# A change to a kernel

A Trainium2 kernel in raw Bass for eight cores. Each change is traced through the code before it is run; then its result is given, and at the end why.

## The inputs

From the reference program:

~~~python
kernel_name = 'mk_sandwich_d1_jaxref_1024_3c224f'
def setup_inputs(seed: int = 0):
    np.random.seed(seed)
    _w = jnp.asarray
    def _L0_attn_setup():
        import jax, jax.numpy as jnp
        import numpy as np
        D_MODEL = 1024
        NUM_HEADS = 16
        D_K = D_MODEL // NUM_HEADS
        key = jax.random.key(seed)
        ks = jax.random.split(key, 9)
        s = 1.0 / np.sqrt(D_MODEL)
        x = jax.random.normal(ks[0], (2, 2048, D_MODEL), dtype=jnp.float32)
        Wq = jax.random.uniform(ks[1], (D_MODEL, D_MODEL), jnp.float32, -s, s)
        bq = jax.random.uniform(ks[2], (D_MODEL,), jnp.float32, -s, s)
        Wk = jax.random.uniform(ks[3], (D_MODEL, D_MODEL), jnp.float32, -s, s)
        bk = jax.random.uniform(ks[4], (D_MODEL,), jnp.float32, -s, s)
        Wv = jax.random.uniform(ks[5], (D_MODEL, D_MODEL), jnp.float32, -s, s)
        bv = jax.random.uniform(ks[6], (D_MODEL,), jnp.float32, -s, s)
        Wo = jax.random.uniform(ks[7], (D_MODEL, D_MODEL), jnp.float32, -s, s)
        bo = jax.random.uniform(ks[8], (D_MODEL,), jnp.float32, -s, s)
        return {'x': x, 'Wq': Wq, 'bq': bq, 'Wk': Wk, 'bk': bk, 'Wv': Wv, 'bv': bv, 'Wo': Wo, 'bo': bo}
    _L0_attn_in = _L0_attn_setup()
    def _L0_ffn_setup():
        import jax, jax.numpy as jnp
        import numpy as np
        DIM = 1024
        HIDDEN = 3072
        SCALE = 1.0 / 127.0
        def _dequant(w_int, dtype):
            return w_int.astype(dtype) * jnp.asarray(SCALE, dtype)
        key = jax.random.key(seed)
        k_x, k_g, k_u, k_d = jax.random.split(key, 4)
        x = jax.random.normal(k_x, (4, 2048, DIM), dtype=jnp.float32)
        w_gate = jax.random.randint(k_g, (HIDDEN, DIM), -127, 128, dtype=jnp.int32)
        w_up = jax.random.randint(k_u, (HIDDEN, DIM), -127, 128, dtype=jnp.int32)
        w_down = jax.random.randint(k_d, (DIM, HIDDEN), -127, 128, dtype=jnp.int32)
        return {'x': x, 'w_gate': w_gate, 'w_up': w_up, 'w_down': w_down}
    _L0_ffn_in = _L0_ffn_setup()
    _d = {
        "L0_attn_x": _L0_attn_in["x"],
        "L0_attn_Wq": _L0_attn_in["Wq"],
        "L0_attn_bq": _L0_attn_in["bq"],
        "L0_attn_Wk": _L0_attn_in["Wk"],
        "L0_attn_bk": _L0_attn_in["bk"],
        "L0_attn_Wv": _L0_attn_in["Wv"],
        "L0_attn_bv": _L0_attn_in["bv"],
        "L0_attn_Wo": _L0_attn_in["Wo"],
        "L0_attn_bo": _L0_attn_in["bo"],
        "L0_ffn_w_gate": _L0_ffn_in["w_gate"],
        "L0_ffn_w_up": _L0_ffn_in["w_up"],
        "L0_ffn_w_down": _L0_ffn_in["w_down"],
    }
    _x0 = _d["L0_attn_x"]
    _d["L0_attn_x"] = jax.random.normal(jax.random.fold_in(jax.random.key(seed), 1), (32, 2048, 1024), dtype=_x0.dtype)
    del _x0
    return _d
~~~

## The kernel

This version passes the check below. Parts that the changes do not touch are left out, as marked.

~~~python
import contextlib
import numpy as np
import concourse.bass as bass
import concourse.mybir as mybir
from concourse.bass_utils import run_bass_kernel_spmd
F32 = mybir.dt.float32
BF16 = mybir.dt.bfloat16
I32 = mybir.dt.int32
AF = mybir.ActivationFunctionType
ALU = mybir.AluOpType
D = 1024
S = 2048
NSEQ = 4
FF = 3072
EPS = 1e-5
QSC = 1.0 / 127.0
NPAIR = 8
NHC = FF // 128
RING = 5
NST = 6
VW = 132
OW = 66
KVW = 2048 + 512 + 16 * VW
NGAP = 128
class Plan:
    def __init__(self, nseq):
        self.nblk = 4 * nseq
        self.items = []
        self.bank = {}
        self.bank_was = {}
        self.bank_now = {}
        self.lnb = {}
        self.lnb_was = {}
        self.lnb_now = {}
        self.of = {}
        self.of_was = {}
        self.of_now = {}
        self.st = {}
        self.st_was = {}
        self.st_now = {}
        self.ring_key = []
        self.ring_no = {}
        self.ring_was = {}
        self.ring_slot = {}
        self.stores_at = {}
        self.res_at = {}
        self.cast_step = {}
        self.nk = 0
        self.nv = 0
        self.kno = {}
        self.vno = {}
    def add(self, *item):
        self.items.append(item)
        return item
    def take_bank(self, item, b):
        self.bank[item] = b
        self.bank_was[item] = self.bank_now.get(b)
        self.bank_now[b] = item
    def take_st(self, item):
        k = len(self.st) % NST
        self.st[item] = k
        self.st_was[item] = self.st_now.get(k)
        self.st_now[k] = item
def resident(kind, blk):
    return kind in "kvq" and blk <= 4
def make_plan(nseq):
    p = Plan(nseq)
    nblk = p.nblk
    npairs = nblk * NPAIR
    fill = {"banks": [6, 7, 4, 5, 0, 1, 2, 3], "i": 0}
    open_bank = [None]
    def next_bank():
        b = fill["banks"][fill["i"] % len(fill["banks"])]
        fill["i"] += 1
        return next_bank() if b == open_bank[0] else b
    tasks = []
    def pump(n):
        for _ in range(n):
            if not tasks:
                return
            task = tasks.pop(0)
            if next(task["gen"], None) is None:
                task["done"] = True
            else:
                tasks.insert(min(1, len(tasks)), task)
    def start_task(gen):
        task = {"gen": gen, "done": False}
        tasks.append(task)
        return task
    def advance(task):
        made = next(task["gen"], None)
        if made is None:
            task["done"] = True
            tasks.remove(task)
        return made != 0
    def ensure(task):
        while not task["done"]:
            assert advance(task), "a task waits for a tile that is still held"
    units_left = {}
    ring = {"loaded": 0, "free": [(sl, None) for sl in range(RING)], "uses": [0] * RING}
    def load_units():
        while ring["loaded"] < len(p.ring_key) and ring["free"]:
            n = ring["loaded"]
            sl, p.ring_was[n] = ring["free"].pop(0)
            ring["uses"][sl] += 1
            p.ring_slot[n] = (sl, ring["uses"][sl])
            p.add("ring", n)
            ring["loaded"] += 1
    last_res = [None]
    def unit_done(key, item):
        if resident(key[0], key[1]):
            last_res[0] = item
            return
        assert p.ring_no[key] < ring["loaded"], "a unit is used before it is loaded"
        units_left[key] -= 1
        if units_left[key] == 0:
            ring["free"].append((p.ring_slot[p.ring_no[key]][0], item))
            load_units()
    lnb_held = [False] * 3
    lnb_sets = {1: [0, 1, 2], 3: [1, 2]}
    def lnb_free(which):
        free = [sl for sl in lnb_sets[which] if not lnb_held[sl]]
        return free[0] if free else None
    def lnb_take(item, sl):
        lnb_held[sl] = True
        p.lnb[item] = sl
        p.lnb_was[item] = p.lnb_now.get(sl)
    def lnb_give(sl, item):
        lnb_held[sl] = False
        p.lnb_now[sl] = item
    def xin_load(n):
        if n < 4 * nblk:
            p.add("xin", n)
    ln1_tasks = {}
    def ln1_task(blk, t4):
        n = 4 * blk + t4
        if t4 >= 2:
            ensure(ln1_tasks[blk][t4 - 2])
        p.take_st(p.add("ln1a", n))
        yield 1
        while lnb_free(1) is None or (t4 > 0 and not ln1_tasks[blk][t4 - 1]["done"]):
            yield 0
        lnb_take(("ln1b", n), lnb_free(1))
        p.add("ln1b", n)
        xin_load(n + 2)
    def ln1_start(blk):
        for t4 in range(4):
            ln1_tasks[blk][t4] = start_task(ln1_task(blk, t4))
    def tr1(blk, t4):
        def go():
            ensure(ln1_tasks[blk][t4])
            item = ("tr1", 4 * blk + t4)
            p.take_bank(item, next_bank())
            p.add(*item)
            lnb_give(p.lnb[("ln1b", 4 * blk + t4)], item)
        return go, ()
    def kq(kind, blk, oc):
        key = (kind, blk, oc // 2)
        def go():
            item = (kind, blk, oc)
            p.take_bank(item, next_bank())
            unit_done(key, item)
            p.kno[item] = p.nk
            p.nk += 1
            p.add(*item)
        return go, (key,)
    def v(blk, n, t4):
        keys = (("v", blk, 2 * n), ("v", blk, 2 * n + 1))
        def go():
            item = ("v", blk, n, t4)
            p.take_bank(item, next_bank())
            for key in keys:
                unit_done(key, item)
            p.vno[item] = p.nv
            p.nv += 1
            p.add(*item)
        return go, keys
    of_task = [None] * 3
    of_busy = [False] * 3
    of_n = [0]
    def of_take(who):
        sl = of_n[0] % 3
        of_n[0] += 1
        while of_busy[sl]:
            assert advance(of_task[sl]), "a norm cannot go on"
        of_busy[sl] = True
        p.of[who] = sl
        p.of_was[who] = p.of_now.get(sl)
    def of_give(who):
        of_busy[p.of[who]] = False
        p.of_now[p.of[who]] = who
    lno_tasks = {}
    def xr_load(n):
        if n < 4 * nblk:
            p.add("xr", n)
# ... lines 196 to 212 left out
    def o(blk, t4, n):
        keys = (("o", blk, 2 * n), ("o", blk, 2 * n + 1))
        def go():
            item = ("o", blk, t4, n)
            p.take_bank(item, next_bank())
            for key in keys:
                unit_done(key, item)
            who = ("o", 4 * blk + t4)
            if n == 0:
                of_take(who)
            p.add(*item)
            if n == 1:
                lno_tasks[4 * blk + t4] = start_task(lno_task(blk, t4))
                of_task[p.of[who]] = lno_tasks[4 * blk + t4]
        return go, keys
    def tr3(blk, t4):
        def go():
            n = 4 * blk + t4
            ensure(lno_tasks[n])
            p.take_bank(("tr3", n), next_bank())
            p.add("tr3", n)
            lnb_give(p.lnb[("lno4", n)], ("tr3", n))
        return go, ()
    def gu(blk, hc, which):
        key = ("g", blk, hc)
        def go():
            item = ("gu"[which], blk, hc)
            p.take_bank(item, next_bank())
            unit_done(key, item)
            p.add(*item)
        return go, (key,)
    fin_tasks = {}
    def fin_task(blk, t4):
        n = 4 * blk + t4
        p.take_st(p.add("fin1", n))
        yield 1
        p.add("fin2", n)
        of_give(("f", n))
        yield 1
        p.add("fin3", n)
# ... lines 253 to 255 left out
        def piece(n, third):
            def go():
                if third == 0:
                    state["b"] = next_bank()
                    p.take_bank(("d", n4, n), state["b"])
                    if n == 0:
                        if t4 >= 2:
                            ensure(fin_tasks[n4 - 2])
                        of_take(("f", n4))
                        p.add("xf", n4)
                open_bank[0] = state["b"] if third < 2 else None
                p.add("d", n4, n, third)
                if third == 2 and n == 1:
                    fin_tasks[n4] = start_task(fin_task(blk, t4))
                    of_task[p.of[("f", n4)]] = fin_tasks[n4]
            return go, ()
        return [piece(n, third) for n in range(2) for third in range(3)]
    def kv_load(P):
        if P < npairs:
            p.stores_at[P] = (p.nk, p.nv)
            p.add("kv", P)
    def tr_a(P):
        p.take_bank(("trA", P), next_bank())
        p.add("trA", P)
    def qk_step(i):
        p.add("qk", i)
    def pv_step(i):
        P = i // 8
        p.add("pv", i)
        if i % 8 == 7:
            kv_load(P + 2)
            p.add("epi", P)
    def t1_list(blk):
        ln1_tasks[blk] = [None] * 4
        return [tr1(blk, t4) for t4 in range(4)]
    def spread(into, extra, lo, hi):
        out = list(into)
        for k in reversed(range(len(extra))):
            out.insert(lo + (k + 1) * (hi - lo) // len(extra), extra[k])
        return out
    def k_list(blk):
        return [kq("k", blk, oc) for oc in range(8)]
    def q_list(blk):
        return [kq("q", blk, oc) for oc in range(8)]
    def v_list(blk):
        return [v(blk, n, t4) for n in range(2) for t4 in range(4)]
    def kv_list(blk):
        return [c for pair in zip(k_list(blk), v_list(blk)) for c in pair]
    pro = t1_list(0) + kv_list(0)
    for blk in range(1, 4):
        pro = spread(pro, t1_list(blk), len(pro) - 8, len(pro))
        if blk == 1:
            pro += q_list(0)
        pro += kv_list(blk)
    pro_end = q_list(1)
    phases = []
    for b in range(nblk):
        place = {}
        def lay(chunks, g0, g1):
            for k, c in enumerate(chunks):
                place.setdefault(g0 + k * (g1 - g0) // len(chunks), []).append(c)
        if b == 0:
            lay(t1_list(4), 2, 10)
            lay(k_list(4) + q_list(4) + v_list(4), 10, 80)
            lay(q_list(2) + q_list(3), 80, NGAP - 4)
        else:
            gus = [gu(b - 1, hc, which) for hc in range(NHC) for which in range(2)]
            ol = [[o(b - 1, t, n) for n in range(2)] for t in range(4)]
# ... lines 324 to 341 left out
                g = lay_at[24 + 2 * t] if b >= 2 else free[16 + 2 * t]
                place.setdefault(g, []).append(t3[t])
        if 5 <= b + 5 < nblk:
            lay(t1_list(b + 5), 104, NGAP)
        phases.append(place)
    last = nblk - 1
    post = []
# ... lines 349 to 355 left out
        for _, keys in chunks:
# ... lines 357 to 361 left out
                    p.ring_no[key] = len(p.ring_key)
                    p.ring_key.append(key)
                units_left[key] += 1
    xin_load(0)
    xin_load(1)
    for u in range(4):
        p.add("res", "k", u)
    ln1_start(0)
    for t4 in range(2):
        ensure(ln1_tasks[0][t4])
    p.add("vobias")
    for u in range(4):
        p.add("res", "v", u)
    for t4 in range(2):
        pro.pop(0)[0]()
        ensure(ln1_tasks[0][t4 + 2])
    for u in range(4):
        p.add("res", "q", u)
    for n, c in enumerate(pro):
        if n in (2, 30, 50):
            ln1_start(1 + (2, 30, 50).index(n))
        c[0]()
        pump(1)
    kv_load(0)
    kv_load(1)
    lnb_sets[1] = [0]
    if nblk > 4:
        ln1_start(4)
    for c in pro_end:
        c[0]()
        pump(1)
    parks = [("park", k, u) for k in "kvq" for u in range(4)]
    late_casts = ([("cast", "o", u) for u in range(4)] + [("cast", "g", u) for u in range(NHC)]
                  + [("castd", u) for u in range(12)])
    fill["banks"] = [6, 7]
    p.attn_was = [p.bank_now.get(b) for b in range(6)]
    late_tr = []
    qk_step(0)
    for b in range(nblk):
        for ss in range(64):
# ... lines 402 to 404 left out
            for part in range(2):
# ... lines 406 to 411 left out
                    load_units()
                    xr_load(0)
                    xr_load(1)
                if late_casts and (gap % 6 == 0 if b else gap < 4 or gap % 6 == 0):
                    item = late_casts.pop(0)
                    p.res_at[item] = last_res[0]
                    p.cast_step[item] = i
                    p.add(*item)
                if parks and gap % 8 == 6:
                    p.add(*parks.pop(0))
                if gap % 16 == 2 and i >= 8:
                    late_tr.append(i // 8 - 1)
# ... lines 424 to 438 left out
COUNTS = {
# ... lines 440 to 447 left out
def tally(items):
    now = {}
    at = {}
    for item in items:
        counts = COUNTS.get(item[0], {})
        if item[0] == "d" and item[3] == 2:
            counts = {"fill": 1, "aev": 1}
        for name, n in counts.items():
            now[name] = now.get(name, 0) + n
            at[(name, item)] = now[name]
    return at
class Waits:
    def __init__(self, e):
        self.e = e
        self.seen = {}
    def wait_ge(self, sem, value):
        if self.seen.get(sem.name, 0) < value:
            self.e.wait_ge(sem, value)
            self.seen[sem.name] = value
def build_program(nseq=NSEQ):
    nblk = 4 * nseq
    plan = make_plan(nseq)
    items = plan.items
    at = tally(items)
    nc = bass.Bass("TRN2", target_bir_lowering=False)
    dram = lambda n, shp, d, kind="Internal": nc.dram_tensor(n, shp, d, kind=kind).ap()
    X = dram("x", [nseq * S, D], F32, "ExternalInput")
    OUT = dram("out", [nseq * S, D], F32, "ExternalOutput")
    WSRC = {k: dram("w" + k, [4, 128, 2048], F32, "ExternalInput") for k in "kqvo"}
    WGU = dram("wgu", [NHC, 128, 2048], I32, "ExternalInput")
    WDN = dram("wdn", [128, NHC * D], I32, "ExternalInput")
    BKT = dram("bkt", [128, 8], F32, "ExternalInput")
    BQT = dram("bqt", [128, 8], F32, "ExternalInput")
    BV = dram("bv", [1, D], F32, "ExternalInput")
    BO = dram("bo", [1, D], F32, "ExternalInput")
    WBF = {k: dram("w" + k + "_bf", [4, 128, 2048], BF16) for k in "kqvo"}
    WBF["g"] = dram("wgu_bf", [NHC, 128, 2048], BF16)
    KD = dram("k_d", [nseq * NPAIR, 128, S], BF16)
    VD = dram("v_d", [nseq * NPAIR, 128, 16 * VW], BF16)
    QD = dram("q_d", [nblk * NPAIR, 128, 512], BF16)
    X1D = dram("x1_d", [nseq * S, D], F32)
    es = contextlib.ExitStack()
    sb = lambda n, shp, d: es.enter_context(nc.sbuf_tensor(n, shp, d)).ap()
    sem = lambda n: es.enter_context(nc.semaphore(n))
# ... lines 492 to 499 left out
    ln3_t = sb("ln3_t", [128, 8 * 512], BF16)
    kv_t = sb("kv_t", [128, 2 * KVW], BF16)
    xin = sb("xin", [128, 2 * D], F32)
    lnb = sb("lnb", [128, 3 * D], BF16)
    xr = sb("xr", [128, 2 * D], F32)
    xf = sb("xf", [128, 2 * D], F32)
    of_t = sb("of_t", [128, 3 * D], F32)
    kst = sb("kst", [128, 2 * 512], BF16)
    vst = sb("vst", [128, 2 * 4 * VW], BF16)
# ... lines 509 to 511 left out
    bkt = sb("bkt_s", [128, 8], F32)
    bqt = sb("bqt_s", [128, 8], F32)
# ... lines 514 to 521 left out
    ps = es.enter_context(nc.psum_tensor("ps", [128, 4096], F32)).ap()
    ps_bf = ps.bitcast(BF16)
    bank = lambda b: ps[:, 512 * b:512 * (b + 1)]
    s_iota = sem("iota_made")
    s_const = sem("constants_made")
    s_bk = sem("bk_loaded")
    s_bq = sem("bq_loaded")
    s_bv = sem("bv_loaded")
    s_bo = sem("bo_loaded")
    s_res = {(k, u): sem("res_%s%d" % (k, u)) for k in "kvq" for u in range(4)}
    s_cast = {(k, u): sem("cast_%s%d" % (k, u)) for k in "kvqo" for u in range(4)}
    s_cast.update({("g", u): sem("cast_g%d" % u) for u in range(NHC)})
    s_wd = [sem("wd_loaded%d" % u) for u in range(12)]
    s_ring = [sem("ring_loaded%d" % i) for i in range(RING)]
    s_xin = [sem("x_loaded%d" % i) for i in range(2)]
    s_xr = [sem("xr_loaded%d" % i) for i in range(2)]
    s_xf = [sem("xf_loaded%d" % i) for i in range(2)]
    s_kst = [sem("kq_stored%d" % i) for i in range(2)]
    s_vst = [sem("v_stored%d" % i) for i in range(2)]
    s_x1s = [sem("x1_stored%d" % i) for i in range(2)]
    s_out = [sem("out_stored%d" % i) for i in range(2)]
    s_kv = [sem("kv_loaded%d" % i) for i in range(2)]
    s_fill = sem("product_made")
# ... lines 545 to 553 left out
    s_ap = sem("norm_applied")
# ... lines 555 to 558 left out
    def wait_bank(w, item):
        was = plan.bank_was[item]
        if was is None:
            return
        if was[0] == "scores":
            w.wait_ge(s_exp, 128 * nblk - 1 + was[1])
        elif was[0] in dve_kinds:
            w.wait_ge(s_dev, at[("dev", was)])
        else:
            w.wait_ge(s_aev, at[("aev", was + (2,) if was[0] == "d" else was)])
    def wait_of(w, who):
        was = plan.of_was[who]
        if was is None:
            return
        if was[0] == "o":
            w.wait_ge(s_x1, at[("x1", ("lno2", was[1]))])
        else:
            w.wait_ge(s_fin, at[("fin", ("fin2", was[1]))])
    def wait_st(w, item):
        was = plan.st_was[item]
        if was is None:
            return
        if was[0] == "ln1a":
            w.wait_ge(s_ap, at[("ap", ("ln1b", was[1]))])
        elif was[0] == "lno1":
            w.wait_ge(s_pool, at[("pool", was)])
        elif was[0] == "lno3":
            w.wait_ge(s_ap, at[("ap", ("lno4", was[1]))])
        else:
            w.wait_ge(s_fin, at[("fin", ("fin3", was[1]))])
    def wait_unit(w, key):
        kind, blk, u = key
        if resident(kind, blk):
            w.wait_ge(s_res[(kind, u)], 16)
        else:
            sl, use = plan.ring_slot[plan.ring_no[key]]
            w.wait_ge(s_ring[sl], 16 * use)
    res_col = {"k": 0, "v": 4 * 2048, "q": 8 * 2048}
    def unit_ap(key):
        kind, blk, u = key
        if resident(kind, blk):
            c0 = res_col[kind] + u * 2048
            return wd_t[:, c0:c0 + 2048]
        s0 = plan.ring_slot[plan.ring_no[key]][0] * 2048
        return ring[:, s0:s0 + 2048]
    def ln1_fm(blk):
        if 1 <= blk <= 3:
            return h_t[:, (blk - 1) * 4096:blk * 4096]
        return ln1_t
    def of_ap(who):
        sl = plan.of[who]
        return of_t[:, sl * D:(sl + 1) * D]
    stat = lambda item: mv[:, 2 * plan.st[item]:2 * plan.st[item] + 2]
    mean_of = lambda item: mv[:, 2 * plan.st[item]:2 * plan.st[item] + 1]
    var_of = lambda item: mv[:, 2 * plan.st[item] + 1:2 * plan.st[item] + 2]
    ve_of = lambda item: rs[:, 2 * plan.st[item]:2 * plan.st[item] + 1]
    rstd_of = lambda item: rs[:, 2 * plan.st[item] + 1:2 * plan.st[item] + 2]
    half = lambda t, n: t[:, (n % 2) * D:(n % 2 + 1) * D]
    def sync_program(e):
        w = Waits(e)
        e.dma_start(out=bkt, in_=BKT).then_inc(s_bk, 16)
        e.dma_start(out=bqt, in_=BQT).then_inc(s_bq, 16)
        for item in items:
            kind = item[0]
            if kind == "xin":
                n = item[1]
                if n >= 2:
                    w.wait_ge(s_ap, at[("ap", ("ln1b", n - 2))])
                e.dma_start(out=half(xin, n), in_=X[128 * n:128 * n + 128, :]).then_inc(
                    s_xin[n % 2], 16)
            elif kind == "park":
                _, k, u = item
                c0 = res_col[k] + u * 2048
# ... lines 632 to 634 left out
            elif kind == "ring":
                n = item[1]
                k, _, u = plan.ring_key[n]
                if plan.ring_was[n] is not None:
                    w.wait_ge(s_fill, at[("fill", plan.ring_was[n])])
                w.wait_ge(s_cast[(k, u)], 16)
                sl = plan.ring_slot[n][0]
                e.dma_start(out=ring[:, sl * 2048:(sl + 1) * 2048], in_=WBF[k][u]).then_inc(
                    s_ring[sl], 16)
            elif kind in ("k", "q"):
                _, blk, oc = item
                sl = plan.kno[item] % 2
                if kind == "k":
                    g = blk % 4
                    dst = KD[(blk // 4) * NPAIR + oc][:, g * 512:(g + 1) * 512]
                else:
                    dst = QD[blk * NPAIR + oc]
                w.wait_ge(s_aev, at[("aev", item)])
                e.dma_start(out=dst, in_=kst[:, sl * 512:(sl + 1) * 512]).then_inc(
                    s_kst[sl], 16)
            elif kind == "v":
                _, blk, n, t4 = item
                sl = plan.vno[item] % 2
                kt = 4 * (blk % 4) + t4
                p0 = (blk // 4) * NPAIR + 4 * n
                dst = VD[p0:p0 + 4, :, kt * VW:(kt + 1) * VW].rearrange("j p c -> p j c")
                w.wait_ge(s_dev, at[("dev", item)])
                e.dma_start(out=dst, in_=vst[:, sl * 4 * VW:(sl + 1) * 4 * VW].rearrange(
                    "p (j c) -> p j c", c=VW)).then_inc(s_vst[sl], 16)
            elif kind == "kv":
                P = item[1]
# ... lines 666 to 668 left out
                src = (blk // 4) * NPAIR + pr
                if P >= 2:
                    w.wait_ge(s_pv, 16 * (P - 1))
                nk, nv = plan.stores_at[P]
                for j in range(2):
                    w.wait_ge(s_kst[j], 16 * ((nk + 1 - j) // 2))
                    w.wait_ge(s_vst[j], 16 * ((nv + 1 - j) // 2))
                e.dma_start(out=kv_t[:, base:base + 2048], in_=KD[src]).then_inc(s_kv[sl], 16)
                e.dma_start(out=kv_t[:, base + 2048:base + 2560],
                            in_=QD[P]).then_inc(s_kv[sl], 16)
                e.dma_start(out=kv_t[:, base + 2560:base + KVW],
                            in_=VD[src]).then_inc(s_kv[sl], 16)
            elif kind == "xr":
                n = item[1]
                if n >= 2:
                    w.wait_ge(s_x1s[n % 2], 16 * (n // 2))
                    w.wait_ge(s_ap, at[("ap", ("lno4", n - 2))])
                e.dma_start(out=half(xr, n), in_=X[128 * n:128 * n + 128, :]).then_inc(
                    s_xr[n % 2], 16)
            elif kind == "lno2":
                n = item[1]
                w.wait_ge(s_x1, at[("x1", item)])
                e.dma_start(out=X1D[128 * n:128 * n + 128, :], in_=half(xr, n)).then_inc(
                    s_x1s[n % 2], 16)
            elif kind == "xf":
                n = item[1]
                if n >= 2:
                    w.wait_ge(s_out[n % 2], 16 * (n // 2))
                w.wait_ge(s_x1s[n % 2], 16 * (n // 2 + 1))
                e.dma_start(out=half(xf, n), in_=X1D[128 * n:128 * n + 128, :]).then_inc(
                    s_xf[n % 2], 16)
            elif kind == "fin3":
                n = item[1]
                w.wait_ge(s_fin, at[("fin", item)])
                e.dma_start(out=OUT[128 * n:128 * n + 128, :], in_=half(xf, n)).then_inc(
                    s_out[n % 2], 16)
        for j in range(2):
            w.wait_ge(s_out[j], 16 * 2 * nblk)
    def tensor_program(e):
        w = Waits(e)
        def transposes(item, slot):
            b = plan.bank[item]
            for c in range(8):
                t = e.transpose(ps_bf[:, 1024 * b + 128 * c:1024 * b + 128 * (c + 1)],
                                lnb[:, slot * D + 128 * c:slot * D + 128 * (c + 1)], ident)
            t.then_inc(s_fill, 1)
        for item in items:
# ... lines 716 to 791 left out
            elif kind == "qk":
                i = item[1]
                P = i // 8
# ... lines 795 to 813 left out
            elif kind == "pv":
                i = item[1]
                P = i // 8
# ... lines 817 to 838 left out
            elif kind == "trA":
                P = item[1]
# ... lines 841 to 848 left out
    def scalar_program(e):
        w = Waits(e)
        for item in items:
            kind = item[0]
            if kind == "tr1":
# ... lines 854 to 859 left out
                elif blk > 4:
                    w.wait_ge(s_fill, at[("fill", ("q", blk - 1, 7))])
                    w.wait_ge(s_fill, at[("fill", ("v", blk - 1, 1, 3))])
                e.activation(
                    ln1_fm(blk).rearrange("p (c t) -> p c t", t=512)[:, :, 128 * t4:128 * t4 + 128],
                    ps_bf[:, 1024 * b:1024 * (b + 1)].rearrange("p (c t) -> p c t", t=128),
                    AF.Copy).then_inc(s_aev, 1)
            elif kind in ("k", "q"):
                oc = item[2]
                m = plan.kno[item]
                sl = m % 2
                w.wait_ge(s_fill, at[("fill", item)])
                w.wait_ge(s_bk, 16)
                w.wait_ge(s_bq, 16)
                if m >= 2:
                    w.wait_ge(s_kst[sl], 16 * (m // 2))
                e.activation(kst[:, sl * 512:(sl + 1) * 512], bank(plan.bank[item]), AF.Identity,
                             bias=(bkt if kind == "k" else bqt)[:, oc:oc + 1]).then_inc(s_aev, 1)
            elif kind == "g":
                _, blk, hc = item
                sl = hc % 2
                w.wait_ge(s_fill, at[("fill", item)])
                was = ("u", blk, hc - 2) if hc >= 2 else ("u", blk - 1, NHC - 2 + hc)
                if ("dev", was) in at:
# ... lines 884 to 902 left out
    def vector_program(e):
        w = Waits(e)
        def statistics(item, src):
            k = plan.st[item]
            wait_st(w, item)
            e.bn_stats(bst[:, 12 * k:12 * k + 6], src[:, 0:512])
            e.bn_stats(bst[:, 12 * k + 6:12 * k + 12], src[:, 512:1024]).then_inc(s_bn, 1)
            w.wait_ge(s_bn, at[("bn", item)] - 1)
            e.bn_aggr(stat(item), bst[:, 12 * k:12 * k + 12].rearrange(
                "p (g x) -> p g x", x=6)).then_inc(s_bn, 1)
        w.wait_ge(s_iota, 2)
        e.tensor_tensor(ident, iot_p, iot_c, ALU.is_equal).then_inc(s_const, 1)
        e.memset(nhalf, -0.5).then_inc(s_const, 1)
        e.memset(vst, 1.0).then_inc(s_const, 1)
        for item in items:
            kind = item[0]
            if kind == "ln1a":
                n = item[1]
                w.wait_ge(s_xin[n % 2], 16 * (n // 2 + 1))
                statistics(item, half(xin, n))
            elif kind == "ln1b":
                n = item[1]
                sl = plan.lnb[item]
                st = ("ln1a", n)
                w.wait_ge(s_pool, at[("pool", st)])
                if plan.lnb_was[item] is not None:
                    w.wait_ge(s_fill, at[("fill", plan.lnb_was[item])])
                e.tensor_scalar(lnb[:, sl * D:(sl + 1) * D], half(xin, n), mean_of(st),
                                rstd_of(st), ALU.subtract, ALU.mult).then_inc(s_ap, 1)
            elif kind == "v":
                n = item[2]
                m = plan.vno[item]
                sl = m % 2
                w.wait_ge(s_fill, at[("fill", item)])
                w.wait_ge(s_bv, 16)
                w.wait_ge(s_const, 3)
                if m >= 2:
                    w.wait_ge(s_vst[sl], 16 * (m // 2))
                heads = lambda a: a.rearrange("p (x c) -> p x c", c=64)
                dst = vst[:, sl * 4 * VW:(sl + 1) * 4 * VW].rearrange(
                    "p (x c) -> p x c", c=OW)[:, :, 0:64]
                e.tensor_tensor(dst, heads(bank(plan.bank[item])),
                                heads(bvb[:, n * 512:(n + 1) * 512]), ALU.add).then_inc(s_dev, 1)
            elif kind == "o":
                _, blk, t4, n = item
                who = ("o", 4 * blk + t4)
                w.wait_ge(s_fill, at[("fill", item)])
                w.wait_ge(s_bo, 16)
                wait_of(w, who)
# ... lines 952 to 977 left out
            elif kind == "tr3":
                n = item[1]
                blk, t4 = n // 4, n % 4
                b = plan.bank[item]
                w.wait_ge(s_fill, at[("fill", item)])
                if blk > 0:
                    w.wait_ge(s_fill, at[("fill", ("u", blk - 1, NHC - 1))])
                e.tensor_copy(
                    ln3_t.rearrange("p (c t) -> p c t", t=512)[:, :, 128 * t4:128 * t4 + 128],
                    ps_bf[:, 1024 * b:1024 * (b + 1)].rearrange(
                        "p (c t) -> p c t", t=128)).then_inc(s_dev, 1)
# ... lines 989 to 1007 left out
            elif kind == "epi":
                P = item[1]
# ... lines 1010 to 1022 left out
            elif kind == "trA":
                P = item[1]
# ... lines 1025 to 1048 left out
    def gpsimd_program(e):
        w = Waits(e)
        def rstd(item, scale, first):
            w.wait_ge(s_bn, at[("bn", item)])
            w.wait_ge(s_const, 2)
            e.tensor_scalar(ve_of(item), var_of(item), scale, EPS, ALU.mult,
                            ALU.add).then_inc(s_pool, 1)
            w.wait_ge(s_pool, first)
            e.tensor_tensor(rstd_of(item), ve_of(item), nhalf, ALU.pow).then_inc(s_pool, 1)
        e.iota(iot_p, [[0, 128]], channel_multiplier=1,
               allow_small_or_imprecise_dtypes=True).then_inc(s_iota, 1)
        e.iota(iot_c, [[1, 128]], channel_multiplier=0,
               allow_small_or_imprecise_dtypes=True).then_inc(s_iota, 1)
        for item in items:
            kind = item[0]
            if kind == "res":
                _, k, u = item
                c0 = res_col[k] + u * 2048
                e.dma_start(out=wd_t[:, c0:c0 + 2048], in_=WSRC[k][u]).then_inc(s_res[(k, u)], 16)
            elif kind == "vobias":
                e.dma_start(out=bvb, in_=BV.broadcast_to([128, D])).then_inc(s_bv, 16)
                e.dma_start(out=bob, in_=BO.broadcast_to([128, D])).then_inc(s_bo, 16)
            elif kind == "cast":
                _, k, u = item
                src = WGU[u] if k == "g" else WSRC[k][u]
                if plan.cast_step[item] > 0:
                    w.wait_ge(s_exp, 2 * plan.cast_step[item])
                e.dma_start(out=WBF[k][u], in_=src).then_inc(s_cast[(k, u)], 16)
            elif kind == "castd":
                u = item[1]
                w.wait_ge(s_exp, 2 * plan.cast_step[item])
                w.wait_ge(s_fill, at[("fill", plan.res_at[item])])
                for k in "kvq":
                    for i in range(4):
# ... lines 1083 to 1118 left out
    def col_units(w):
        return c(f(w).reshape(8, 128, 4, 2, 128).transpose(2, 1, 3, 0, 4).reshape(4, 128, 2048))
    def row_units(w):
        return c(f(w).reshape(2, 4, 128, 2, 512).transpose(3, 0, 2, 1, 4).reshape(4, 128, 2048))
# ... lines 1123 to 1130 left out
        bkt=c(f(bk).reshape(8, 128).T), bqt=c(f(bq).reshape(8, 128).T),
# ... lines 1132 to 1139 left out
_NC_CACHE = None
def kernel(L0_attn_x, L0_attn_Wq, L0_attn_bq, L0_attn_Wk, L0_attn_bk,
# ... lines 1142 to 1144 left out
    if _NC_CACHE is None:
        _NC_CACHE = build_program()
# ... lines 1147 to 1150 left out
    res = run_bass_kernel_spmd(nc, in_maps, core_ids=list(range(8)))
# ... lines 1152 to 1154 left out
~~~

## The check

Each version is built for the chip and then run in the instruction-level simulator with its race detector on. The run must end, and the outputs must be finite and agree with the reference within bounds. A version can fail by a data race, a semaphore race, a deadlock, NaN or inf, wrong values, a read of memory that it has not written, or a refusal by the build. The simulator fills memory that was never written with NaN and refuses most reads of bytes that still belong to an earlier tile.

## Change 1, to the kernel above

~~~diff
--- before.py
+++ after.py
@@ -22,6 +22,9 @@
 OW = 66
 KVW = 2048 + 512 + 16 * VW
 NGAP = 128
+NEK = 8
+NEV = 7
+NX4 = 20
 class Plan:
     def __init__(self, nseq):
         self.nblk = 4 * nseq
@@ -45,10 +48,13 @@
         self.stores_at = {}
         self.res_at = {}
         self.cast_step = {}
-        self.nk = 0
-        self.nv = 0
-        self.kno = {}
-        self.vno = {}
+        self.cast_after = {}
+        self.kslot = {}
+        self.vslot = {}
+        self.kuses = [0] * (2 + NEK)
+        self.vuses = [0] * (2 + NEV)
+        self.nk = [0, 0]
+        self.nv = [0, 0]
     def add(self, *item):
         self.items.append(item)
         return item
@@ -56,6 +62,18 @@
         self.bank[item] = b
         self.bank_was[item] = self.bank_now.get(b)
         self.bank_now[b] = item
+    def take_kst(self, item):
+        early = resident(item[0], item[1])
+        k = 2 + self.nk[1] % NEK if early else self.nk[0] % 2
+        self.nk[early] += 1
+        self.kuses[k] += 1
+        self.kslot[item] = (k, self.kuses[k])
+    def take_vst(self, item):
+        early = resident(item[0], item[1])
+        k = 2 + self.nv[1] % NEV if early else self.nv[0] % 2
+        self.nv[early] += 1
+        self.vuses[k] += 1
+        self.vslot[item] = (k, self.vuses[k])
     def take_st(self, item):
         k = len(self.st) % NST
         self.st[item] = k
@@ -63,6 +81,17 @@
         self.st_now[k] = item
 def resident(kind, blk):
     return kind in "kvq" and blk <= 4
+def xin_slot(n):
+    if n < NX4:
+        return n % 4, n // 4 + 1, n - 4 if n >= 4 else None
+    use = NX4 // 4 + (n - NX4) // 2 + 1
+    return n % 2, use, n - 2 if n >= NX4 + 2 else n - 4
+def xin_next(n):
+    if n < NX4 - 4:
+        return n + 4
+    if n < NX4 - 2:
+        return n + 4
+    return n + 2 if n >= NX4 else None
 def make_plan(nseq):
     p = Plan(nseq)
     nblk = p.nblk
@@ -129,7 +158,7 @@
         lnb_held[sl] = False
         p.lnb_now[sl] = item
     def xin_load(n):
-        if n < 4 * nblk:
+        if n is not None and n < 4 * nblk:
             p.add("xin", n)
     ln1_tasks = {}
     def ln1_task(blk, t4):
@@ -142,7 +171,19 @@
             yield 0
         lnb_take(("ln1b", n), lnb_free(1))
         p.add("ln1b", n)
-        xin_load(n + 2)
+        xin_load(xin_next(n))
+    def ln1a_early(blk, t4):
+        def go():
+            p.take_st(p.add("ln1a", 4 * blk + t4))
+        return go, ()
+    def ln1b_early(blk, t4):
+        def go():
+            n = 4 * blk + t4
+            lnb_take(("ln1b", n), lnb_free(1))
+            p.add("ln1b", n)
+            xin_load(xin_next(n))
+            ln1_tasks[blk][t4] = {"done": True}
+        return go, ()
     def ln1_start(blk):
         for t4 in range(4):
             ln1_tasks[blk][t4] = start_task(ln1_task(blk, t4))
@@ -160,8 +201,7 @@
             item = (kind, blk, oc)
             p.take_bank(item, next_bank())
             unit_done(key, item)
-            p.kno[item] = p.nk
-            p.nk += 1
+            p.take_kst(item)
             p.add(*item)
         return go, (key,)
     def v(blk, n, t4):
@@ -171,8 +211,7 @@
             p.take_bank(item, next_bank())
             for key in keys:
                 unit_done(key, item)
-            p.vno[item] = p.nv
-            p.nv += 1
+            p.take_vst(item)
             p.add(*item)
         return go, keys
     of_task = [None] * 3
@@ -272,7 +311,7 @@
         return [piece(n, third) for n in range(2) for third in range(3)]
     def kv_load(P):
         if P < npairs:
-            p.stores_at[P] = (p.nk, p.nv)
+            p.stores_at[P] = (tuple(p.kuses), tuple(p.vuses))
             p.add("kv", P)
     def tr_a(P):
         p.take_bank(("trA", P), next_bank())
@@ -301,12 +340,11 @@
         return [v(blk, n, t4) for n in range(2) for t4 in range(4)]
     def kv_list(blk):
         return [c for pair in zip(k_list(blk), v_list(blk)) for c in pair]
-    pro = t1_list(0) + kv_list(0)
+    pro = t1_list(0) + k_list(0) + v_list(0)
     for blk in range(1, 4):
         pro = spread(pro, t1_list(blk), len(pro) - 8, len(pro))
-        if blk == 1:
-            pro += q_list(0)
         pro += kv_list(blk)
+    pro += q_list(0)
     pro_end = q_list(1)
     phases = []
     for b in range(nblk):
@@ -315,9 +353,13 @@
             for k, c in enumerate(chunks):
                 place.setdefault(g0 + k * (g1 - g0) // len(chunks), []).append(c)
         if b == 0:
-            lay(t1_list(4), 2, 10)
-            lay(k_list(4) + q_list(4) + v_list(4), 10, 80)
-            lay(q_list(2) + q_list(3), 80, NGAP - 4)
+            t1 = t1_list(4)
+            lay(q_list(2) + q_list(3), 3, 51)
+            for t in range(4):
+                place.setdefault(24 + 6 * t, []).append(ln1a_early(4, t))
+                place.setdefault(26 + 6 * t, []).append(ln1b_early(4, t))
+                place.setdefault(29 + 6 * t, []).append(t1[t])
+            lay(k_list(4) + q_list(4) + v_list(4), 54, NGAP - 2)
         else:
             gus = [gu(b - 1, hc, which) for hc in range(NHC) for which in range(2)]
             ol = [[o(b - 1, t, n) for n in range(2)] for t in range(4)]
@@ -362,37 +404,51 @@
                     p.ring_no[key] = len(p.ring_key)
                     p.ring_key.append(key)
                 units_left[key] += 1
-    xin_load(0)
-    xin_load(1)
-    for u in range(4):
-        p.add("res", "k", u)
-    ln1_start(0)
-    for t4 in range(2):
-        ensure(ln1_tasks[0][t4])
+    parks = [("park", k, u) for k in "kvq" for u in range(4)]
+    late_casts = ([("cast", "o", u) for u in range(4)] + [("cast", "g", u) for u in range(NHC)]
+                  + [("castd", u) for u in range(12)])
+    for n in range(4):
+        xin_load(n)
+    first = [(ln1a_early(0, t), ln1b_early(0, t)) for t in range(4)]
+    first[0][0][0]()
+    first[1][0][0]()
+    p.add("res", "k", 0)
+    first[0][1][0]()
+    first[2][0][0]()
+    p.add("res", "k", 1)
+    first[1][1][0]()
+    first[3][0][0]()
+    p.add("res", "k", 2)
+    p.add("res", "k", 3)
+    first[2][1][0]()
     p.add("vobias")
     for u in range(4):
         p.add("res", "v", u)
-    for t4 in range(2):
-        pro.pop(0)[0]()
-        ensure(ln1_tasks[0][t4 + 2])
-    for u in range(4):
-        p.add("res", "q", u)
+    pro.pop(0)[0]()
+    first[3][1][0]()
+    chunk = 0
     for n, c in enumerate(pro):
-        if n in (2, 30, 50):
-            ln1_start(1 + (2, 30, 50).index(n))
+        if n in (3, 24, 44):
+            ln1_start(1 + (3, 24, 44).index(n))
         c[0]()
         pump(1)
+        if c[1]:
+            chunk += 1
+            if chunk in (17, 19, 21, 23):
+                p.res_at[("res", "q", (chunk - 17) // 2)] = last_res[0]
+                p.add("res", "q", (chunk - 17) // 2)
+            if chunk > 24 and chunk % 6 == 0:
+                item = late_casts.pop(0)
+                p.cast_after[item] = last_res[0]
+                p.add(*item)
+            if 24 < chunk <= 72 and chunk % 6 == 3:
+                p.add(*parks.pop(0))
     kv_load(0)
     kv_load(1)
     lnb_sets[1] = [0]
-    if nblk > 4:
-        ln1_start(4)
     for c in pro_end:
         c[0]()
         pump(1)
-    parks = [("park", k, u) for k in "kvq" for u in range(4)]
-    late_casts = ([("cast", "o", u) for u in range(4)] + [("cast", "g", u) for u in range(NHC)]
-                  + [("castd", u) for u in range(12)])
     fill["banks"] = [6, 7]
     p.attn_was = [p.bank_now.get(b) for b in range(6)]
     late_tr = []
@@ -412,12 +468,12 @@
                     load_units()
                     xr_load(0)
                     xr_load(1)
-                if late_casts and (gap % 6 == 0 if b else gap < 4 or gap % 6 == 0):
+                if late_casts and (128 * b + gap) % 7 == 0:
                     item = late_casts.pop(0)
                     p.res_at[item] = last_res[0]
                     p.cast_step[item] = i
                     p.add(*item)
-                if parks and gap % 8 == 6:
+                if parks and gap % 12 == 5:
                     p.add(*parks.pop(0))
                 if gap % 16 == 2 and i >= 8:
                     late_tr.append(i // 8 - 1)
@@ -533,11 +589,11 @@
     s_cast.update({("g", u): sem("cast_g%d" % u) for u in range(NHC)})
     s_wd = [sem("wd_loaded%d" % u) for u in range(12)]
     s_ring = [sem("ring_loaded%d" % i) for i in range(RING)]
-    s_xin = [sem("x_loaded%d" % i) for i in range(2)]
+    s_xin = [sem("x_loaded%d" % i) for i in range(4)]
     s_xr = [sem("xr_loaded%d" % i) for i in range(2)]
     s_xf = [sem("xf_loaded%d" % i) for i in range(2)]
-    s_kst = [sem("kq_stored%d" % i) for i in range(2)]
-    s_vst = [sem("v_stored%d" % i) for i in range(2)]
+    s_kst = [sem("kq_stored%d" % i) for i in range(2 + NEK)]
+    s_vst = [sem("v_stored%d" % i) for i in range(2 + NEV)]
     s_x1s = [sem("x1_stored%d" % i) for i in range(2)]
     s_out = [sem("out_stored%d" % i) for i in range(2)]
     s_kv = [sem("kv_loaded%d" % i) for i in range(2)]
@@ -614,18 +670,35 @@
     ve_of = lambda item: rs[:, 2 * plan.st[item]:2 * plan.st[item] + 1]
     rstd_of = lambda item: rs[:, 2 * plan.st[item] + 1:2 * plan.st[item] + 2]
     half = lambda t, n: t[:, (n % 2) * D:(n % 2 + 1) * D]
+    xf_bf = xf.bitcast(BF16)
+    def xin_ap(n):
+        return half(xin if xin_slot(n)[0] < 2 else xr, n)
+    def kst_ap(sl):
+        if sl < 2:
+            return kst[:, sl * 512:(sl + 1) * 512]
+        return ln3_t[:, (sl - 2) * 512:(sl - 1) * 512]
+    def vst_ap(sl):
+        if sl < 2:
+            return vst[:, sl * 4 * VW:(sl + 1) * 4 * VW]
+        return xf_bf[:, (sl - 2) * 4 * VW:(sl - 1) * 4 * VW]
+    early_k = [sum(resident(k, blk) for k, blk, oc in plan.kslot if plan.kslot[(k, blk, oc)][0] == j)
+               for j in range(2 + NEK)]
+    early_v = [sum(sl == j for sl, use in plan.vslot.values()) if j >= 2 else 0
+               for j in range(2 + NEV)]
     def sync_program(e):
         w = Waits(e)
-        e.dma_start(out=bkt, in_=BKT).then_inc(s_bk, 16)
-        e.dma_start(out=bqt, in_=BQT).then_inc(s_bq, 16)
         for item in items:
             kind = item[0]
             if kind == "xin":
                 n = item[1]
-                if n >= 2:
-                    w.wait_ge(s_ap, at[("ap", ("ln1b", n - 2))])
-                e.dma_start(out=half(xin, n), in_=X[128 * n:128 * n + 128, :]).then_inc(
-                    s_xin[n % 2], 16)
+                sl, _, was = xin_slot(n)
+                if was is not None:
+                    w.wait_ge(s_ap, at[("ap", ("ln1b", was))])
+                e.dma_start(out=xin_ap(n), in_=X[128 * n:128 * n + 128, :]).then_inc(
+                    s_xin[sl], 16)
+                if n == 3:
+                    e.dma_start(out=bkt, in_=BKT).then_inc(s_bk, 16)
+                    e.dma_start(out=bqt, in_=BQT).then_inc(s_bq, 16)
             elif kind == "park":
                 _, k, u = item
                 c0 = res_col[k] + u * 2048
@@ -643,23 +716,23 @@
                     s_ring[sl], 16)
             elif kind in ("k", "q"):
                 _, blk, oc = item
-                sl = plan.kno[item] % 2
+                sl = plan.kslot[item][0]
                 if kind == "k":
                     g = blk % 4
                     dst = KD[(blk // 4) * NPAIR + oc][:, g * 512:(g + 1) * 512]
                 else:
                     dst = QD[blk * NPAIR + oc]
                 w.wait_ge(s_aev, at[("aev", item)])
-                e.dma_start(out=dst, in_=kst[:, sl * 512:(sl + 1) * 512]).then_inc(
+                e.dma_start(out=dst, in_=kst_ap(sl)).then_inc(
                     s_kst[sl], 16)
             elif kind == "v":
                 _, blk, n, t4 = item
-                sl = plan.vno[item] % 2
+                sl = plan.vslot[item][0]
                 kt = 4 * (blk % 4) + t4
                 p0 = (blk // 4) * NPAIR + 4 * n
                 dst = VD[p0:p0 + 4, :, kt * VW:(kt + 1) * VW].rearrange("j p c -> p j c")
                 w.wait_ge(s_dev, at[("dev", item)])
-                e.dma_start(out=dst, in_=vst[:, sl * 4 * VW:(sl + 1) * 4 * VW].rearrange(
+                e.dma_start(out=dst, in_=vst_ap(sl).rearrange(
                     "p (j c) -> p j c", c=VW)).then_inc(s_vst[sl], 16)
             elif kind == "kv":
                 P = item[1]
@@ -669,10 +742,11 @@
                 src = (blk // 4) * NPAIR + pr
                 if P >= 2:
                     w.wait_ge(s_pv, 16 * (P - 1))
-                nk, nv = plan.stores_at[P]
-                for j in range(2):
-                    w.wait_ge(s_kst[j], 16 * ((nk + 1 - j) // 2))
-                    w.wait_ge(s_vst[j], 16 * ((nv + 1 - j) // 2))
+                kuses, vuses = plan.stores_at[P]
+                for j in range(2 + NEK):
+                    w.wait_ge(s_kst[j], 16 * kuses[j])
+                for j in range(2 + NEV):
+                    w.wait_ge(s_vst[j], 16 * vuses[j])
                 e.dma_start(out=kv_t[:, base:base + 2048], in_=KD[src]).then_inc(s_kv[sl], 16)
                 e.dma_start(out=kv_t[:, base + 2048:base + 2560],
                             in_=QD[P]).then_inc(s_kv[sl], 16)
@@ -683,6 +757,8 @@
                 if n >= 2:
                     w.wait_ge(s_x1s[n % 2], 16 * (n // 2))
                     w.wait_ge(s_ap, at[("ap", ("lno4", n - 2))])
+                else:
+                    w.wait_ge(s_ap, at[("ap", ("ln1b", NX4 - 2 + n))])
                 e.dma_start(out=half(xr, n), in_=X[128 * n:128 * n + 128, :]).then_inc(
                     s_xr[n % 2], 16)
             elif kind == "lno2":
@@ -694,6 +770,9 @@
                 n = item[1]
                 if n >= 2:
                     w.wait_ge(s_out[n % 2], 16 * (n // 2))
+                else:
+                    for j in range(2, 2 + NEV):
+                        w.wait_ge(s_vst[j], 16 * early_v[j])
                 w.wait_ge(s_x1s[n % 2], 16 * (n // 2 + 1))
                 e.dma_start(out=half(xf, n), in_=X1D[128 * n:128 * n + 128, :]).then_inc(
                     s_xf[n % 2], 16)
@@ -866,14 +945,13 @@
                     AF.Copy).then_inc(s_aev, 1)
             elif kind in ("k", "q"):
                 oc = item[2]
-                m = plan.kno[item]
-                sl = m % 2
+                sl, use = plan.kslot[item]
                 w.wait_ge(s_fill, at[("fill", item)])
                 w.wait_ge(s_bk, 16)
                 w.wait_ge(s_bq, 16)
-                if m >= 2:
-                    w.wait_ge(s_kst[sl], 16 * (m // 2))
-                e.activation(kst[:, sl * 512:(sl + 1) * 512], bank(plan.bank[item]), AF.Identity,
+                if use > 1:
+                    w.wait_ge(s_kst[sl], 16 * (use - 1))
+                e.activation(kst_ap(sl), bank(plan.bank[item]), AF.Identity,
                              bias=(bkt if kind == "k" else bqt)[:, oc:oc + 1]).then_inc(s_aev, 1)
             elif kind == "g":
                 _, blk, hc = item
@@ -914,12 +992,14 @@
         e.tensor_tensor(ident, iot_p, iot_c, ALU.is_equal).then_inc(s_const, 1)
         e.memset(nhalf, -0.5).then_inc(s_const, 1)
         e.memset(vst, 1.0).then_inc(s_const, 1)
+        e.memset(xf_bf[:, 0:NEV * 4 * VW], 1.0).then_inc(s_const, 1)
         for item in items:
             kind = item[0]
             if kind == "ln1a":
                 n = item[1]
-                w.wait_ge(s_xin[n % 2], 16 * (n // 2 + 1))
-                statistics(item, half(xin, n))
+                sl, use, _ = xin_slot(n)
+                w.wait_ge(s_xin[sl], 16 * use)
+                statistics(item, xin_ap(n))
             elif kind == "ln1b":
                 n = item[1]
                 sl = plan.lnb[item]
@@ -927,19 +1007,18 @@
                 w.wait_ge(s_pool, at[("pool", st)])
                 if plan.lnb_was[item] is not None:
                     w.wait_ge(s_fill, at[("fill", plan.lnb_was[item])])
-                e.tensor_scalar(lnb[:, sl * D:(sl + 1) * D], half(xin, n), mean_of(st),
+                e.tensor_scalar(lnb[:, sl * D:(sl + 1) * D], xin_ap(n), mean_of(st),
                                 rstd_of(st), ALU.subtract, ALU.mult).then_inc(s_ap, 1)
             elif kind == "v":
                 n = item[2]
-                m = plan.vno[item]
-                sl = m % 2
+                sl, use = plan.vslot[item]
                 w.wait_ge(s_fill, at[("fill", item)])
                 w.wait_ge(s_bv, 16)
-                w.wait_ge(s_const, 3)
-                if m >= 2:
-                    w.wait_ge(s_vst[sl], 16 * (m // 2))
+                w.wait_ge(s_const, 4)
+                if use > 1:
+                    w.wait_ge(s_vst[sl], 16 * (use - 1))
                 heads = lambda a: a.rearrange("p (x c) -> p x c", c=64)
-                dst = vst[:, sl * 4 * VW:(sl + 1) * 4 * VW].rearrange(
+                dst = vst_ap(sl).rearrange(
                     "p (x c) -> p x c", c=OW)[:, :, 0:64]
                 e.tensor_tensor(dst, heads(bank(plan.bank[item])),
                                 heads(bvb[:, n * 512:(n + 1) * 512]), ALU.add).then_inc(s_dev, 1)
@@ -982,6 +1061,9 @@
                 w.wait_ge(s_fill, at[("fill", item)])
                 if blk > 0:
                     w.wait_ge(s_fill, at[("fill", ("u", blk - 1, NHC - 1))])
+                else:
+                    for j in range(2, 2 + NEK):
+                        w.wait_ge(s_kst[j], 16 * early_k[j])
                 e.tensor_copy(
                     ln3_t.rearrange("p (c t) -> p c t", t=512)[:, :, 128 * t4:128 * t4 + 128],
                     ps_bf[:, 1024 * b:1024 * (b + 1)].rearrange(
@@ -1064,6 +1146,8 @@
             if kind == "res":
                 _, k, u = item
                 c0 = res_col[k] + u * 2048
+                if item in plan.res_at:
+                    w.wait_ge(s_fill, at[("fill", plan.res_at[item])])
                 e.dma_start(out=wd_t[:, c0:c0 + 2048], in_=WSRC[k][u]).then_inc(s_res[(k, u)], 16)
             elif kind == "vobias":
                 e.dma_start(out=bvb, in_=BV.broadcast_to([128, D])).then_inc(s_bv, 16)
@@ -1071,7 +1155,9 @@
             elif kind == "cast":
                 _, k, u = item
                 src = WGU[u] if k == "g" else WSRC[k][u]
-                if plan.cast_step[item] > 0:
+                if item in plan.cast_after:
+                    w.wait_ge(s_fill, at[("fill", plan.cast_after[item])])
+                elif plan.cast_step[item] > 0:
                     w.wait_ge(s_exp, 2 * plan.cast_step[item])
                 e.dma_start(out=WBF[k][u], in_=src).then_inc(s_cast[(k, u)], 16)
             elif kind == "castd":
~~~

### Trace

1. The diff, hunk by hunk.
- Constants: NEK = 8, NEV = 7, NX4 = 20.
- Plan: `nk`, `nv`, `kno`, `vno` become `take_kst`/`take_vst` slots with use counts. Early (resident) items use slots 2 and up.
- `xin_slot`/`xin_next`: four x slots for tiles 0..19, then two. Slots 2 and 3 lie in `xr`.
- `ln1a_early`/`ln1b_early`: norm pieces placed by hand.
- `kv_load` keeps tuples of uses.
- Prologue order: q_list(0) moves last, and k before v for block 0.
- Phase 0 layout: q2/q3 at gaps 3..51, block 4's norms and transposes at 24..47, block 4's k, q and v at 54..126.
- Start: x tiles, res loads, and some casts and parks move into the prologue. The later cast and park cadence changes.
- `s_xin`, `s_kst`, `s_vst` grow. Early staging is placed in `ln3_t` (k/q) and `xf` (v).
- Sync, scalar and vector waits follow the new slots, and gpsimd gets `s_fill` waits for moved res loads and casts. A third constant memset covers `xf_bf`.

2. x slots. Tile 0: slot 0, use 1, no predecessor. Tile 4: slot 0, use 2, predecessor 0. Tile 19: slot 3, use 5. Tile 20: `20 // 4 + 0 + 1 = 6`, slot 0, predecessor 16, which did hold slot 0. Tile 22: slot 0, use 7, predecessor 20. `xin_next` gives 16→20, 17→21, 18→None, 20→22, so each tile is loaded once. Slots 2 and 3 map to `half(xr, n)`. Does the real `xr` load overwrite tiles 18 and 19? `w.wait_ge(s_ap, at[("ap", ("ln1b", NX4 - 2 + n))])` names exactly 18 and 19, which closes it.

3. Early k/q staging. Forty k and forty q items over eight slots make ten uses per slot. `ln3_t` has 8 × 512 columns, so `(sl - 1) * 512` ends at 4096 at most. A reuse waits `16 * (use - 1)` on that slot's own semaphore. The first tr3 writes to `ln3_t` wait `16 * early_k[j]` on vector; later tr3 items follow on that queue. The overlay is ordered.

4. Early v staging. 7 × 4 × 132 = 3696 bf16 columns, within the 4096 of `xf_bf`. The pad columns come from `e.memset(xf_bf[:, 0:NEV * 4 * VW], 1.0)`, and the v writes wait `s_const` 4. The first two xf loads wait all `early_v` stores on sync. Vector writes SBUF here, which it may do.

5. lnb slots at the start. ln1b 0, 1, 2 take slots 0, 1, 2. `pro.pop(0)[0]()` runs tr1(0,0), which gives slot 0 back, and ln1b 3 takes it. In phase 0, `lnb_sets[1] = [0]`: ln1b_early(4,t) at 26+6t, tr1 at 29+6t, so the slot is free again before 32+6t. No `None` slot arises there from the printed pieces.

6. Resident q loads. `res q u` waits the fill of `last_res`, an earlier item, and its users come after chunk 64. Casts in the prologue: chunks 30, 36, ..., 72, eight of them. Parks: 27, ..., 69, eight, with the other four at gaps 5, 17, 29, 41 of phase 0. The 32 remaining casts at one in seven gaps run into phase 1, with the `castd` items last, after the parks. The castd body is partly left out, so nothing is concluded from it.

7. Block 4's chunks against `ln1_t`. `ln1_fm` returns `ln1_t` for blocks 0, 4, 5 and up. Block 4's chunks are now laid with `lay(k_list(4) + q_list(4) + v_list(4), 54, NGAP - 2)`: 24 chunks, `54 + 3k`. The v chunks (k = 16..23) fall on 102, 105, 108, 111, 114, 117, 120, 123, so v(4,1,3) is at gap 123. What else is laid in phase 0? The unchanged `if 5 <= b + 5 < nblk: lay(t1_list(b + 5), 104, NGAP)` holds for b = 0, as nblk = 16. It puts tr1(5,0..3) at 104, 110, 116, 122. Before the change block 4's chunks ended below gap 80, so those transposes came after them; now they precede v(4,1,3).

8. What does scalar do at tr1(5,0)? The printed branch `elif blk > 4:` holds `w.wait_ge(s_fill, at[("fill", ("v", blk - 1, 1, 3))])`, for blk = 5 the fill of v(4,1,3). `tally` numbers fills in item order, so this value counts every fill through gap 123. Scalar therefore stands at gap 104 until tensor has made the fill of gap 123.

9. Can tensor get there? Fill banks are `[6, 7]`. tr1(5,0) at 104 takes one, v(4,0,1) at 105 the other, and v(4,0,2) at 108 the first again, unless a trA in between moves that by one item. `wait_bank` makes the next taker wait `s_aev` of tr1(5,0), which scalar increments only after its wait. Thus tensor cannot pass about gap 108. Tensor's own wait lines are left out, but `bank_was` and `wait_bank` exist for this use.

10. A second link is independent of the fill banks. The Trainium skill's PSUM page states that the ScalarE queue is strict FIFO, so the softmax activations of later gaps cannot pass the blocked tr1. Score banks are refilled under `s_exp` waits, so the attention steps between gaps 104 and 123 stall as well. Lines placing `place` entries (424 to 438) are left out; the printed gap numbers serve as item order, as the early norm layout requires.

11. Could the wait be met by some other increment? `s_fill` comes from tensor products alone in the printed lines, and its count through gap 123 includes v(4,1,3) itself. The cycle is scalar tr1(5,0) → tensor v(4,1,3) → tensor v(4,0,2) earlier on its queue → `s_aev` of tr1(5,0). Nothing breaks it.

12. Weighing: the overlays of steps 2 to 4 are each closed by their waits. The moved block 4 layout crosses the unchanged block 5 transposes, and the cycle is set by program order, so it is met on every schedule. The forecast is that the kernel stops in phase 0 of attention, around gap 104 to 110, with scalar and tensor waiting on each other.

Verdict before the run: it deadlocks (chance of passing: 5 in 100).

### Result

The version deadlocked.

~~~text
DeadlockException: Deadlock detected!
simulate(): machine quiescent with 5 timeline(s) still parked — deadlock:
  Core 0: ACT waits for PE, PE waits for ACT.
  Core 0: ACT is stuck at I-49641 (EventSemaphore, just before kernel.py:942): product_made (Sem208) is 141 and must be >= 151. PE I-5861 (Matmult, kernel.py:827) would add 1, but comes 14 instructions after I-5847, where PE is stuck; 1522 more instructions would add to it.
  Core 0: PE is stuck at I-5847 (EventSemaphore, just before kernel.py:889): exp_made (Sem211) is 108 and must be >= 109. ACT I-49645 (Activation, kernel.py:978) would add 1, but comes 4 instructions after I-49641, where ACT is stuck; 1939 more instructions would add to it.
  Core 0: PL is stuck at I-57708 (EventSemaphore, just before kernel.py:1162): exp_made (Sem211) is 108 and must be >= 112. ACT I-49645 (Activation, kernel.py:978) would add 1, but comes 4 instructions after I-49641, where ACT is stuck; 1939 more instructions would add to it.
  Core 0: SP is stuck at I-435 (EventSemaphore, just before kernel.py:735): dve_evacuated (Sem214) is 40 and must be >= 41. DVE I-43656 (TensorTensor, kernel.py:1023) would add 1, but comes 2 instructions after I-43654, where DVE is stuck; 1175 more instructions would add to it.
  Core 0: DVE is stuck at I-43654 (EventSemaphore, just before kernel.py:1023): product_made (Sem208) is 141 and must be >= 142. PE I-5861 (Matmult, kernel.py:827) would add 1, but comes 14 instructions after I-5847, where PE is stuck; 1522 more instructions would add to it.
~~~

## Trying a fix

Steps 7 to 10 found it: ACT at `product_made` 151 is `tr1(5,0)` awaiting `v(4,1,3)`; the count is 141. PE's `exp_made` 109 against 108 is step 10's link. With `tr1(5,0)` left at gap 104, block 4's chunks are to precede it; the `54, NGAP - 2` range put the last of them later.

~~~diff
--- before.py
+++ after.py
@@ -360,5 +360,5 @@
                 place.setdefault(26 + 6 * t, []).append(ln1b_early(4, t))
                 place.setdefault(29 + 6 * t, []).append(t1[t])
-            lay(k_list(4) + q_list(4) + v_list(4), 54, NGAP - 2)
+            lay(k_list(4) + q_list(4) + v_list(4), 54, 102)
         else:
             gus = [gu(b - 1, hc, which) for hc in range(NHC) for which in range(2)]
~~~

The 24 chunks now fall on `54 + 2k`, the last on gap 100, before `tr1(5,0)` at 104, so scalar waits only for earlier products. Their norms and transposes still end at gap 47. The denser chunks reuse banks and staging slots sooner, but under the same waits. The main risk is a hidden fault in phase 1: the last `castd` moves from about gap 84 to 89, and the lines that place its users are left out. Chance of passing: 80 in 100.

The patched version passed the check.

The run confirms that the shorter range removes the deadlock and hides no second fault in the simulator; the patched version was not run on a chip. The patch cures the fault and adds no wait. It gives up the spread of block 4's chunks over gaps 101 to 123. The forecast's `castd` shift from 84 to 89 is right in number, but it comes from change 1, not from the patch.

## Why change 1 failed

The deciding rule, from the code, is that an in-order queue must not wait for a product that needs its own later work. The Trainium skill's PSUM page calls ScalarE's queue strict FIFO, so a chip would hang too.

Before the change, `lay(k_list(4) + q_list(4) + v_list(4), 10, 80)` put the last chunk at gap 77, ahead of block 5's first transpose.

The trace in hindsight. The forecast was right. Step 7 decided it, with the gap numbers 104 and 123, and step 8 named the blocking wait. Step 11 names a cycle that the run did not reach, "tensor v(4,0,2) earlier on its queue → `s_aev` of tr1(5,0)": PE stopped before that product, so the cycle that was met is the one of step 10, through the softmax activations. Step 9's bank wait was not reached in the run either, and it rested on left-out tensor lines, as step 10 did on left-out placing lines. The message bears out step 10's item order, and the patched version passed once the moved chunks ended ahead of the transposes.

To carry over. When a change moves work to later gaps in a hand-laid schedule, compute the last gap of the moved list and compare it with every unchanged list whose engine waits for that work. An in-order engine that waits for a later item deadlocks when that item, or work queued ahead of it, needs something that the waiting engine does only after the wait.
